# A change to a kernel

A Trainium2 kernel in raw Bass. Each change is traced through the code before it is run; then its result is given, and at the end why.

## The inputs

From the reference program:

~~~python
kernel_name = 'mk_conv_attn_hybrid_d4_conv_nchw128_9806b4'
~~~

The reference program's inputs, by name, type and shape:

~~~text
x: float32 [4, 128, 64, 64]
L0_conv_w_value: float32 [128, 128]
L0_conv_b_value: float32 [128]
L0_conv_w_off: float32 [128, 256]
L0_conv_b_off: float32 [256]
L0_conv_w_out: float32 [128, 128]
L0_conv_b_out: float32 [128]
L0_conv_bn_gamma: float32 [128]
L0_conv_bn_beta: float32 [128]
L0_conv_bn_mean: float32 [128]
L0_conv_bn_var: float32 [128]
L1_conv_lin1_w: float32 [128, 128]
L1_conv_lin1_b: float32 [128]
L1_conv_dw_w: float32 [128, 1, 3, 3]
L1_conv_dw_b: float32 [128]
L1_conv_fc_in_w: float32 [128, 32]
L1_conv_mam_in_w: float32 [2, 32, 257]
L1_conv_mam_conv_w: float32 [2, 192, 4]
L1_conv_mam_conv_b: float32 [2, 192]
L1_conv_mam_dt_bias: float32 [2, 1]
L1_conv_mam_A_log: float32 [2, 1]
L1_conv_mam_D: float32 [2, 1]
L1_conv_mam_norm_w: float32 [2, 64]
L1_conv_mam_out_w: float32 [2, 64, 32]
L1_conv_fc_out_w: float32 [32, 128]
L1_conv_bn_g: float32 [128]
L1_conv_bn_b: float32 [128]
L1_conv_conv4_w: float32 [128, 128]
L1_conv_conv4_b: float32 [128]
L2_attn_theta_attn: float32 [8]
L2_attn_phi_ffn: float32 [8]
L2_attn_w1: float32 [2048, 8]
L2_attn_b1: float32 [2048]
L2_attn_w2: float32 [128, 2048]
L2_attn_b2: float32 [128]
L2_attn_gamma1: float32 [128]
L2_attn_beta1: float32 [128]
L2_attn_gamma2: float32 [128]
L2_attn_beta2: float32 [128]
L2_ffn_router_w: float32 [128, 8]
L2_ffn_router_b: float32 [8]
L2_ffn_expert_w: float32 [8, 128, 128]
L2_ffn_expert_b: float32 [8, 128]
L3_attn_W1: float32 [256, 16]
L3_attn_b1: float32 [16]
L3_attn_w2: float32 [16, 1]
L3_attn_b2: float32 [1]
L3_ffn_router_w: float32 [128, 8]
L3_ffn_router_b: float32 [8]
L3_ffn_expert_w: float32 [8, 128, 128]
L3_ffn_expert_b: float32 [8, 128]
~~~

## The kernel

This version passes the check below. Parts that the changes do not touch are left out, as marked.

~~~python
from contextlib import ExitStack, contextmanager
import numpy as np
import concourse.bass as bass
from concourse import mybir
F32 = mybir.dt.float32
BF16 = mybir.dt.bfloat16
I32 = mybir.dt.int32
ACT = mybir.ActivationFunctionType
ALU = mybir.AluOpType
AX = mybir.AxisListType
P = 128
NB, HH, WW = 4, 64, 64
# ... lines 13 to 36 left out
    before = p[:, None] <= p[None, :]
# ... lines 38 to 47 left out
def stage_semaphores(nc, tag):
    used = []
    def sem(name):
        used.append(nc.alloc_semaphore(tag + name))
        nc.gpsimd.sem_inc(used[-1], 1)
# ... lines 53 to 63 left out
def deform_layer(nc, d, X, C, near, far_flag):
# ... lines 65 to 70 left out
    with stage_semaphores(nc, tag) as sem, ExitStack() as ctx:
# ... lines 72 to 144 left out
        def _(v):
# ... lines 146 to 156 left out
            with v.Fori(0, NB) as b:
# ... lines 158 to 180 left out
                v.sem_inc(om_ready, 1)
# ... lines 182 to 219 left out
            if near:
                end = Chain(v, vector_end)
                end(v.tensor_reduce(RM1[:, :], RMX[:, :], AX.X, ALU.max))
                v.sem_inc(reach_ready, 1)
# ... lines 224 to 276 left out
        def _(t):
            t.wait_ge(loaded, 1 + 16 * n_loads)
            t.wait_ge(cleared, 1 + 3)
            t.sem_inc(mm_done, 2)
# ... lines 281 to 679 left out
TT = NB * NT
GT = 8
GW = GT * P
NG = TT // GT
# ... lines 684 to 733 left out
                            v.bn_stats(N.stats[:, bass.ds((i * 8 + r * 4 + k) * 6, 6)], tp[:, r, k * P:(k + 1) * P])
                        v.tensor_copy(T[:, bass.ds(i * 2 * BANK + r * BANK, BANK)], tp[:, r, :]).then_inc(stored, 1)
                v.wait_ge(stored, 1 + TT // 4)
                N.vector(v, Chain(v, chain), var_ready, std_ready)
            @block.scalar
            def _(a):
                N.scalar(a, var_ready, std_ready)
def quantum_layer(nc, d, T, C, N):
    nf = 2048 // P
    with stage_semaphores(nc, "qa_") as sem, ExitStack() as ctx:
        def sb(name, shape, dt=F32):
            return ctx.enter_context(nc.sbuf_tensor("qa_" + name, shape, dt))
        V = sb("x1", [P, TT * P])
        Q9 = sb("q_and_one", [P, TT * 9 + 36])
        q9 = Q9[:, 0:TT * 9].rearrange("p (t k) -> p t k", k=9)
        U, A, KR, CS = (sb(n, [P, 2, GW]) for n in ("normed", "angle", "turns", "cosine"))
        QT = sb("q_T", [P, 2, BANK])
        W1S, W1T = sb("w1_b1", [P, nf, 32]), sb("w1_T", [P, nf // 4, P])
        W2S, W2T = V[:, 0:nf * P], sb("w2_T", [P, nf, P])
        FS = A
        TH8, PH8, CP8, PK8 = (sb(n, [P, 8]) for n in ("theta", "phi", "cos_phi", "phi_turns"))
        G1, B1, G2, B2R = (sb(n, [P, P]) for n in ("gamma1", "beta1", "gamma2", "beta2"))
        B2 = sb("b2", [P, 1])
        QS = sb("q_block", [P, 2, 4, 4, 32])
        hp = ctx.enter_context(nc.psum_tensor("qa_hidden", [P, 4, BANK], F32))
        fo = ctx.enter_context(nc.psum_tensor("qa_out", [P, 2, BANK], F32))
        qp, fp = (ctx.enter_context(nc.psum_tensor("qa_" + n, [P, BANK], F32)) for n in ("q_turned", "out_turned"))
        cleared, loaded, w_turned, w_stored, weights_ready = sem("cleared"), sem("loaded"), sem("w_turned"), sem("w_stored"), sem("weights_ready")
        with nc.Block() as block:
            @block.sync
            def _(sp):
                def load(dst, src):
                    sp.dma_start(dst, src, allow_slow_non_contiguous=True).then_inc(loaded, 16)
                load(W2S, d["L2_attn_w2"])
                sp.wait_ge(cleared, 1 + 1)
                load(W1S[:, :, 0:8], d["L2_attn_w1"].rearrange("(n p) k -> p n k", p=P))
                load(W1S[:, :, 8:9], d["L2_attn_b1"].rearrange("(n p a) -> p n a", p=P, a=1))
                load(B2[:, :], d["L2_attn_b2"].rearrange("(c a) -> c a", a=1))
                load(TH8[:, :], d["L2_attn_theta_attn"].partition_broadcast(P))
                load(PH8[:, :], d["L2_attn_phi_ffn"].partition_broadcast(P))
                for dst, n in ((G1, "gamma1"), (B1, "beta1"), (G2, "gamma2"), (B2R, "beta2")):
                    load(dst[:, :], d["L2_attn_" + n].partition_broadcast(P))
                sp.wait_ge(loaded, 1 + 160)
            @block.gpsimd
            def _(pool):
                pool.memset(W1S[:, :, :], 0.0).then_inc(cleared, 1)
                pool.memset(Q9[:, TT * 9:], 0.0).then_inc(cleared, 1)
                pool.memset(QS[:, :, :, :, :], 0.0).then_inc(cleared, 1)
            @block.tensor
            def _(t):
                t.wait_ge(loaded, 1 + 160)
                for i in range(nf // 4):
                    if i >= 2:
                        t.wait_ge(w_stored, 1 + 2 * (i - 1))
                    for k in range(4):
                        t.transpose(hp[:, i % 2, k * P:(k + 1) * P], W2S[:, (4 * i + k) * P:(4 * i + k + 1) * P], C["ident"])
                    last = t.transpose(hp[:, 2 + i % 2, 0:P], W1S[:, 4 * i:4 * i + 4, :].rearrange("p a b -> p (a b)"), C["ident"])
                    last.then_inc(w_turned, 1)
            @block.vector
            def _(v):
                v.wait_ge(loaded, 1 + 160)
                ch = Chain(v, weights_ready)
                v.tensor_scalar(TH8[:, :], TH8[:, :], INV2PI, 0.25, ALU.mult, ALU.add)
                ch(v.tensor_scalar(PH8[:, :], PH8[:, :], INV2PI, 0.25, ALU.mult, ALU.add))
                ch(v.tensor_scalar(PK8[:, :], PH8[:, :], ROUND, ROUND, ALU.add, ALU.subtract))
                ch(v.tensor_tensor(PH8[:, :], PH8[:, :], PK8[:, :], ALU.subtract))
                v.memset(q9[:, :, 8:9], 1.0)
                for i in range(nf // 4):
                    v.wait_ge(w_turned, 1 + i + 1)
                    v.tensor_copy(W2T[:, 4 * i:4 * i + 4, :].rearrange("p a b -> p (a b)"), hp[:, i % 2, :]).then_inc(w_stored, 1)
                    v.tensor_copy(W1T[:, i, :], hp[:, 2 + i % 2, 0:P]).then_inc(w_stored, 1)
            @block.scalar
            def _(a):
                a.wait_ge(weights_ready, 1 + 3)
                a.activation(CP8[:, :], PH8[:, :], ACT.Sin, scale=TWOPI)
        u_ready, r_ready, cs_ready, cp_ready, cp_step, v_ready, chain, va, sa = (
            sem(n) for n in ("u_ready", "angle_ready", "cosine_ready", "products_ready", "product_step", "v_ready", "vector_angle", "var1", "std1"))
        c2, c2s = sem("vector_norm1"), sem("v_sum")
        with nc.Block() as block:
            @block.scalar
# ... lines 814 to 821 stand in the diff
                    for r in range(2):
                        a.wait_ge(r_ready, 1 + i * 2 + r + 1)
                        a.activation(CS[:, r, :], A[:, r, :], ACT.Sin, scale=TWOPI).then_inc(cs_ready, 1)
                N.scalar(a, va, sa)
            @block.gpsimd
            def _(pool):
                with pool.Fori(0, NG // 2) as i:
                    for r in range(2):
                        pool.wait_ge(cs_ready, 1 + i * 2 + r + 1)
                        c = CS[:, r, :].rearrange("p (a k) -> p a k", k=8)
                        for k in range(1, 8):
                            last = pool.tensor_tensor(c[:, :, k], c[:, :, k], c[:, :, k - 1], ALU.mult)
                            if k < 7:
                                last.then_inc(cp_step, 1)
                                pool.wait_ge(cp_step, 1 + (i * 2 + r) * 6 + k)
# ... lines 837 to 842 stand in the diff
                        v.wait_ge(u_ready, 1 + i * 2 + r + 1)
                        ch(v.scalar_tensor_tensor(A[:, r, :].rearrange("p (a k) -> p a k", k=8), U[:, r, :].rearrange("p (a k) -> p a k", k=8), INV2PI,
                                                  TH8[:, :].unsqueeze(1).to_broadcast([P, GW // 8, 8]), ALU.mult, ALU.add))
                        ch(v.tensor_scalar(KR[:, r, :], A[:, r, :], ROUND, ROUND, ALU.add, ALU.subtract))
                        v.tensor_tensor(A[:, r, :], A[:, r, :], KR[:, r, :], ALU.subtract).then_inc(r_ready, 1)
                    for r in range(2):
                        n = i * 2 + r
                        v.wait_ge(cp_ready, 1 + n + 1)
                        u, c = (z[:, r, :].rearrange("p (a k) -> p a k", k=8) for z in (U, CS))
                        w = V[:, bass.ds(n * GW, GW)].rearrange("p (a k) -> p a k", k=8)
                        v.tensor_tensor(w[:, :, 0:1], u[:, :, 0:1], c[:, :, 7:8], ALU.add)
                        v.tensor_tensor(w[:, :, 1:8], u[:, :, 1:8], c[:, :, 1:8], ALU.add).then_inc(c2s, 1)
                        v.wait_ge(c2s, 1 + n + 1)
# ... lines 856 to 862 stand in the diff
        with nc.Block() as block:
# ... lines 864 to 871 stand in the diff
                a.wait_ge(qr, 1 + 1)
# ... lines 873 to 878 stand in the diff
                        u = U[:, r, :].rearrange("p (t c) -> p t c", c=P)
                        w = V[:, bass.ds(n * GW, GW)].rearrange("p (t c) -> p t c", c=P)
                        v.wait_ge(w_ready, 1 + n + 1)
                        v.tensor_tensor(u, u, G1[:, :].unsqueeze(1).to_broadcast([P, GT, P]), ALU.mult).then_inc(g_step, 1)
                        v.wait_ge(g_step, 1 + 2 * n + 1)
# ... lines 884 to 890 stand in the diff
                v.wait_ge(qs_ready, 1 + 1)
                v.tensor_tensor(q9[:, :, 0:8], KQ.rearrange("p (t k) -> p t k", k=8), CP8[:, :].unsqueeze(1).to_broadcast([P, TT, 8]), ALU.mult)
        qb_ready, qt_turned, qt_ready, h_ready, ha, hv, fo_ready, fs_ready, ft_ready, v2_ready, c4, vb, sb_ = (
            sem(n) for n in ("q_copied", "q_turned", "q_T_ready", "hidden", "hidden_by_scalar", "hidden_by_vector", "ffn_out", "ffn_stored", "ffn_turned", "x1_ffn", "vector_norm2", "var2", "std2"))
        vsum = sem("x1_sum")
        UNITS = TT // 4
        UN_ = 4
        NQ = nf // 4
        def hidden_rows(s_, g):
            return (KR, U)[s_ % 2][:, g // 2, g % 2 * BANK:g % 2 * BANK + BANK]
        with nc.Block() as block:
            @block.gpsimd
            def _(pool):
                def copy(m, r):
                    for g in range(4):
                        last = pool.tensor_copy(QS[:, r, :, g, 0:9], Q9[:, bass.ds(m * 36, 36)].rearrange("p (t k) -> p t k", k=9))
                    last.then_inc(qb_ready, 1)
                copy(0, 0)
                with pool.Fori(0, UNITS // 2) as turn:
                    i = turn * 2
                    for r in range(2):
                        pool.wait_ge(qt_turned, 1 + i + r)
                        copy(i + r + 1, (r + 1) % 2)
            @block.tensor
            def _(t):
                def turn_q(m, r):
                    t.wait_ge(qb_ready, 1 + m + 1)
                    t.wait_ge(qt_ready, 1 + m)
                    for k in range(4):
                        last = t.transpose(qp[:, k * P:(k + 1) * P], QS[:, r, k, :, :].rearrange("p g c -> p (g c)"), C["ident"])
                    last.then_inc(qt_turned, 1)
                def second(i, s_):
                    r, q = s_ // NQ, s_ % NQ
                    t.wait_ge(ha, 1 + i * 2 * NQ + 2 * s_ + 2)
                    t.wait_ge(hv, 1 + i * 2 * NQ + 2 * s_ + 2)
                    if q == 0:
                        t.wait_ge(fs_ready, 1 + i + max(r - 1, 0))
                    for g in range(4):
                        last = t.matmul(fo[:, r % 2, :], W2T[:, 4 * q + g, :], hidden_rows(s_, g), start=q == 0 and g == 0, stop=q == NQ - 1 and g == 3)
                    if q == NQ - 1:
                        last.then_inc(fo_ready, 1)
                def turn_out(i, r):
                    t.wait_ge(fs_ready, 1 + i + r + 1)
                    t.wait_ge(v2_ready, 1 + i + r)
                    for k in range(4):
                        last = t.transpose(fp[:, k * P:(k + 1) * P], FS[:, r % 2, k * P:(k + 1) * P], C["ident"])
                    last.then_inc(ft_ready, 1)
                turn_q(0, 0)
                with t.Fori(0, UNITS // UN_) as turn:
                    i = turn * UN_
                    for s_ in range(UN_ * NQ):
                        r, q = s_ // NQ, s_ % NQ
                        if q == 0:
                            t.wait_ge(qt_ready, 1 + i + r + 1)
                        t.wait_ge(ha, 1 + i * 2 * NQ + 2 * s_)
                        t.wait_ge(hv, 1 + i * 2 * NQ + 2 * s_)
                        for g in range(4):
                            t.matmul(hp[:, g, :], W1T[32 * g:32 * g + 9, q, :], QT[32 * g:32 * g + 9, r % 2, :], start=True, stop=True, tile_position=(32 * g, 0)).then_inc(h_ready, 1)
                        if s_:
                            second(i, s_ - 1)
                        if q == 1 and r:
                            turn_out(i, r - 1)
                        if q == 2:
                            turn_q(i + r + 1, (r + 1) % 2)
                    second(i, UN_ * NQ - 1)
                    turn_out(i, UN_ - 1)
            @block.scalar
            def _(a):
                def store_q(m, r):
                    a.wait_ge(qt_turned, 1 + m + 1)
                    a.activation(QT[:, r, :], qp[:, :], ACT.Copy).then_inc(qt_ready, 1)
                def store_out(i, r):
                    a.wait_ge(fo_ready, 1 + i + r + 1)
                    a.activation(FS[:, r % 2, 0:BANK], fo[:, r % 2, :], ACT.Identity, bias=B2[:, 0:1]).then_inc(fs_ready, 1)
                store_q(0, 0)
                with a.Fori(0, UNITS // UN_) as turn:
                    i = turn * UN_
                    for s_ in range(UN_ * NQ):
                        r, q = s_ // NQ, s_ % NQ
                        for g in (0, 2):
                            a.wait_ge(h_ready, 1 + i * nf + s_ * 4 + g + 1)
                            a.activation(hidden_rows(s_, g), hp[:, g, :], ACT.Relu).then_inc(ha, 1)
                        if q == 0 and r:
                            store_out(i, r - 1)
                        if q == 2:
                            store_q(i + r + 1, (r + 1) % 2)
                    store_out(i, UN_ - 1)
                N.scalar(a, vb, sb_)
            @block.vector
            def _(v):
                def add_out(i, r):
                    n, at = i + r, bass.ds(i * BANK + r * BANK, BANK)
                    v.wait_ge(ft_ready, 1 + n + 1)
                    v.tensor_tensor(V[:, at], V[:, at], fp[:, :], ALU.add).then_inc(vsum, 1)
                    v.wait_ge(vsum, 1 + n + 1)
                    for k in range(4):
                        last = v.bn_stats(N.stats[:, bass.ds(i * 24 + (r * 4 + k) * 6, 6)], V[:, bass.ds(i * BANK + (r * 4 + k) * P, P)])
                    last.then_inc(v2_ready, 1)
                with v.Fori(0, UNITS // UN_) as turn:
                    i = turn * UN_
                    for s_ in range(UN_ * NQ):
                        r, q = s_ // NQ, s_ % NQ
                        for g in (1, 3):
                            v.wait_ge(h_ready, 1 + i * nf + s_ * 4 + g + 1)
                            v.tensor_scalar(hidden_rows(s_, g), hp[:, g, :], 0.0, None, ALU.max).then_inc(hv, 1)
                        if q == 1 and r:
                            add_out(i, r - 1)
                    add_out(i, UN_ - 1)
                v.wait_ge(v2_ready, 1 + UNITS)
                N.vector(v, Chain(v, c4), vb, sb_)
        w5, g5, x5, c5, vc, sc = (sem(n) for n in ("out_normed", "out_step", "out_added", "vector_norm3", "var3", "std3"))
        with nc.Block() as block:
# ... lines 1003 to 1016 stand in the diff
                        ch = Chain(v, g5, n * 3)
                        u = U[:, r, :].rearrange("p (t c) -> p t c", c=P)
                        w = T[:, bass.ds(n * GW, GW)]
                        v.wait_ge(w5, 1 + n + 1)
                        ch(v.tensor_tensor(u, u, G2[:, :].unsqueeze(1).to_broadcast([P, GT, P]), ALU.mult))
                        ch(v.tensor_tensor(u, u, B2R[:, :].unsqueeze(1).to_broadcast([P, GT, P]), ALU.add))
                        ch(v.tensor_tensor(w, w, U[:, r, :], ALU.add))
# ... lines 1024 to 1030 stand in the diff
def moe_layer(nc, d, T, C, N, tag, last_norm):
    with stage_semaphores(nc, tag) as sem, ExitStack() as ctx:
        def sb(name, shape, dt=F32):
            return ctx.enter_context(nc.sbuf_tensor(tag + name, shape, dt))
        UT = sb("normed_T", [P, TT * P])
        UN, UB = sb("normed", [P, 2, BANK]), sb("normed_T_block", [P, 2, BANK])
        RW, RB, EW = sb("router_w", [P, EX]), sb("router_b", [P, EX]), sb("expert_w", [P, EX, P])
        EB, EH, ER = sb("expert_b", [3, EX * P]), sb("expert_b_part", [3, EX * P], BF16), sb("expert_b_parts", [3, EX * P], BF16)
        ON = sb("ones", [3, P], BF16)
        LG, S1, S2, TMP = (sb(n, [P, TT * EX]) for n in ("logits", "first", "second", "scratch"))
        M1, M2, F1 = (sb(n, [P, TT]) for n in ("max1", "max2", "pick"))
        PRD, HS, RD = sb("weighted", [P, 2, EX * P]), sb("half_sum", [P, 2, EX * P // 2]), sb("moe_out", [P, 2, P])
        lg3, s13, s23, tm3 = (z[:, :].rearrange("p (t e) -> p t e", e=EX) for z in (LG, S1, S2, TMP))
        up = ctx.enter_context(nc.psum_tensor(tag + "turned", [P, 2, BANK], F32))
        lp = ctx.enter_context(nc.psum_tensor(tag + "logit_sums", [P, 2, BANK], F32))
        ep = ctx.enter_context(nc.psum_tensor(tag + "experts", [P, 2, 2, BANK], F32))
        loaded, prep, un_ready, turned, ub_ready, lp_ready, lg_ready, kept = (
            sem(n) for n in ("loaded", "bias_parts", "un_ready", "turned", "ut_ready", "logits", "logits_ready", "ut_kept"))
        with nc.Block() as block:
            @block.sync
            def _(sp):
                for dst, src in ((RW[:, :], d[tag + "router_w"]), (RB[:, :], d[tag + "router_b"].partition_broadcast(P)),
                                 (EW[:, :, :], d[tag + "expert_w"].rearrange("e d c -> d e c")),
                                 (EB[:, :], d[tag + "expert_b"].rearrange("e c -> (e c)").partition_broadcast(3))):
                    sp.dma_start(dst, src).then_inc(loaded, 16)
                sp.wait_ge(loaded, 1 + 64)
            @block.scalar
            def _(a):
                with a.Fori(0, TT // 8) as i:
                    for r in range(2):
                        a.wait_ge(turned, 1 + i * 2)
                        for k in range(4):
                            last = N.apply(a, UN[:, r, k * P:(k + 1) * P], T[:, bass.ds((i * 2 + r) * BANK + k * P, P)], (i * 2 + r) * 4, k)
                        last.then_inc(un_ready, 1)
            @block.tensor
            def _(t):
                t.wait_ge(loaded, 1 + 64)
                with t.Fori(0, TT // 8) as i:
                    for r in range(2):
                        n = i * 2 + r
                        t.wait_ge(un_ready, 1 + n + 1)
                        for k in range(4):
                            last = t.transpose(up[:, r, k * P:(k + 1) * P], UN[:, r, k * P:(k + 1) * P], C["ident"])
                        last.then_inc(turned, 1)
                    for r in range(2):
                        n = i * 2 + r
                        t.wait_ge(ub_ready, 1 + n + 1)
                        for k in range(4):
                            last = t.matmul(lp[:, r, k * EX:(k + 1) * EX], UB[:, r, k * P:(k + 1) * P], RW[:, :], start=True, stop=True)
                        last.then_inc(lp_ready, 1)
            @block.gpsimd
            def _(pool):
                with pool.Fori(0, TT // 8) as i:
                    for r in range(2):
                        pool.wait_ge(ub_ready, 1 + i * 2 + r + 1)
                        pool.tensor_copy(UT[:, bass.ds((i * 2 + r) * BANK, BANK)], UB[:, r, :]).then_inc(kept, 1)
            @block.vector
            def _(v):
                v.wait_ge(loaded, 1 + 64)
                ch = Chain(v, prep)
                v.memset(ON[:, :], 1.0)
                ch(v.tensor_copy(EH[:, :], EB[:, :]))
                ch(v.tensor_scalar(ER[:, :], EH[:, :], C["ident"][0:3, 0:1], None, ALU.mult))
                for k in (1, 2):
                    ch(v.tensor_tensor(EB[:, :], EB[:, :], EH[:, :], ALU.subtract))
                    ch(v.tensor_copy(EH[:, :], EB[:, :]))
                    ch(v.scalar_tensor_tensor(ER[:, :], EH[:, :], C["ident"][0:3, k:k + 1], ER[:, :], ALU.mult, ALU.add))
                with v.Fori(0, TT // 8) as i:
                    for r in range(2):
                        n = i * 2 + r
                        v.wait_ge(turned, 1 + n + 1)
                        v.wait_ge(kept, 1 + i * 2)
                        v.wait_ge(lp_ready, 1 + i * 2)
                        v.tensor_copy(UB[:, r, :], up[:, r, :]).then_inc(ub_ready, 1)
                    for r in range(2):
                        n = i * 2 + r
                        v.wait_ge(lp_ready, 1 + n + 1)
                        v.tensor_tensor(LG[:, bass.ds(n * 4 * EX, 4 * EX)].rearrange("p (t e) -> p t e", e=EX), lp[:, r, 0:4 * EX].rearrange("p (t e) -> p t e", e=EX),
                                        RB[:, :].unsqueeze(1).to_broadcast([P, 4, EX]), ALU.add).then_inc(lg_ready, 1)
        chain, diff_ready, e_ready, gates = sem("gate_steps"), sem("gate_diff"), sem("gate_exp"), sem("gates_ready")
# ... lines 1111 to 1203 left out
def additive_attention_layer(nc, d, T, C, N):
    tag = "aa_"
    with stage_semaphores(nc, tag) as sem, ExitStack() as ctx:
# ... lines 1207 to 1231 left out
        with nc.Block() as block:
# ... lines 1233 to 1314 left out
            def _(t):
# ... lines 1316 to 1318 left out
                t.sem_inc(th_used, NR // 4)
# ... lines 1320 to 1511 left out
~~~

## The check

Each version is built for the chip and then run in the instruction-level simulator with its race detector on. The run must end, and the outputs must be finite and agree with the reference within bounds. A version can fail by a data race, a semaphore race, a deadlock, NaN or inf, wrong values, a read of memory that it has not written, or a refusal by the build. The simulator fills memory that was never written with NaN and refuses most reads of bytes that still belong to an earlier tile.

## Change 1, to the kernel above

~~~diff
--- before.py
+++ after.py
@@ -814,8 +814,8 @@
             def _(a):
                 a.activation(CS[:, 0, 0:1], CP8[:, 0:1], ACT.Sin)
                 with a.Fori(0, NG // 2) as i:
-                    a.wait_ge(v_ready, 1 + i * 2)
-                    for r in range(2):
+                    for r in range(2):
+                        a.wait_ge(v_ready, 1 + 1 + i * 2 + r)
                         for k in range(GT):
                             last = N.apply(a, U[:, r, k * P:(k + 1) * P], T[:, bass.ds((i * 2 + r) * GW + k * P, P)], (i * 2 + r) * GT, k)
                         last.then_inc(u_ready, 1)
@@ -837,6 +837,7 @@
                         last.then_inc(cp_ready, 1)
             @block.vector
             def _(v):
+                v.sem_inc(v_ready, 2)
                 with v.Fori(0, NG // 2) as i:
                     ch = Chain(v, chain, i * 4)
                     for r in range(2):
@@ -856,7 +857,7 @@
                         for k in range(GT):
                             last = v.bn_stats(N.stats[:, bass.ds((n * GT + k) * 6, 6)], V[:, bass.ds(n * GW + k * P, P)])
                         last.then_inc(v_ready, 1)
-                v.wait_ge(v_ready, 1 + NG)
+                v.wait_ge(v_ready, 1 + 2 + NG)
                 N.vector(v, Chain(v, c2), va, sa)
         w_ready, x1_ready, g_step, qr, qk, qs_ready = (sem(n) for n in ("w_ready", "x1_ready", "scaled", "q_angle", "q_turns", "q_sine"))
         CQ, KQ = CS[:, :, :].rearrange("p a n -> p (a n)")[:, 0:TT * 8], A[:, :, :].rearrange("p a n -> p (a n)")[:, 0:TT * 8]
@@ -864,8 +865,8 @@
             @block.scalar
             def _(a):
                 with a.Fori(0, NG // 2) as i:
-                    a.wait_ge(x1_ready, 1 + i * 2)
-                    for r in range(2):
+                    for r in range(2):
+                        a.wait_ge(x1_ready, 1 + 1 + i * 2 + r)
                         for k in range(GT):
                             last = N.apply(a, U[:, r, k * P:(k + 1) * P], V[:, bass.ds((i * 2 + r) * GW + k * P, P)], (i * 2 + r) * GT, k)
                         last.then_inc(w_ready, 1)
@@ -873,6 +874,7 @@
                 a.activation(KQ, CQ, ACT.Sin, scale=TWOPI).then_inc(qs_ready, 1)
             @block.vector
             def _(v):
+                v.sem_inc(x1_ready, 2)
                 with v.Fori(0, NG // 2) as i:
                     for r in range(2):
                         n = i * 2 + r
@@ -884,7 +886,7 @@
                         v.tensor_tensor(w, u, B1[:, :].unsqueeze(1).to_broadcast([P, GT, P]), ALU.add).then_inc(g_step, 1)
                         v.wait_ge(g_step, 1 + 2 * n + 2)
                         v.tensor_scalar(CQ[:, bass.ds(n * GT * 8, GT * 8)].rearrange("p (t k) -> p t k", k=8), w[:, :, 0:8], INV2PI, 0.25, ALU.mult, ALU.add).then_inc(x1_ready, 1)
-                v.wait_ge(x1_ready, 1 + NG)
+                v.wait_ge(x1_ready, 1 + 2 + NG)
                 v.tensor_scalar(KQ, CQ, ROUND, ROUND, ALU.add, ALU.subtract).then_inc(qk, 1)
                 v.wait_ge(qk, 1 + 1)
                 v.tensor_tensor(CQ, CQ, KQ, ALU.subtract).then_inc(qr, 1)
@@ -1003,14 +1005,15 @@
             @block.scalar
             def _(a):
                 with a.Fori(0, NG // 2) as i:
-                    a.wait_ge(x5, 1 + i * 2)
-                    for r in range(2):
+                    for r in range(2):
+                        a.wait_ge(x5, 1 + 1 + i * 2 + r)
                         for k in range(GT):
                             last = N.apply(a, U[:, r, k * P:(k + 1) * P], V[:, bass.ds((i * 2 + r) * GW + k * P, P)], (i * 2 + r) * GT, k)
                         last.then_inc(w5, 1)
                 N.scalar(a, vc, sc)
             @block.vector
             def _(v):
+                v.sem_inc(x5, 2)
                 with v.Fori(0, NG // 2) as i:
                     for r in range(2):
                         n = i * 2 + r
@@ -1024,7 +1027,7 @@
                         for k in range(GT):
                             last = v.bn_stats(N.stats[:, bass.ds((n * GT + k) * 6, 6)], T[:, bass.ds(n * GW + k * P, P)])
                         last.then_inc(x5, 1)
-                v.wait_ge(x5, 1 + NG)
+                v.wait_ge(x5, 1 + 2 + NG)
                 N.vector(v, Chain(v, c5), vc, sc)
 EX = 8
 BIG = 1.0e30
~~~

### Trace

1. Hunks in order.
 - Block 2 of `quantum_layer`, scalar: `a.wait_ge(v_ready, 1 + i * 2)`, once per trip, becomes `1 + 1 + i * 2 + r`, once per slot. It guards `U[:, r]`.
 - Block 2, vector: `v.sem_inc(v_ready, 2)` is added as the first instruction, and the closing wait becomes `1 + 2 + NG`.
 - Block 3: the same on `x1_ready`, in scalar wait, vector `sem_inc` and final wait.
 - Block 5: the same on `x5`.
 - No buffer, shape, bank or operand changes.

2. The constants. `NB * HH * WW / P` = 4·64·64/128 gives TT = 128, if `NT` is 32 (its line is left out). Then NG = 128/8 = 16, the loops make 8 trips, and units n = 2i + r run from 0 to 15.

3. The arithmetic of `v_ready`, with both starting increments landed. `nc.gpsimd.sem_inc(used[-1], 1)` gives 1 and the new line makes 3.
 - Unit 0 waits for 2 and unit 1 for 3; both pass at once and their slots are fresh.
 - Unit 2 (i=1, r=0) waits for 4, so one completed unit, which is unit 0, the previous user of slot 0.
 - Unit 3 waits for 5, so units 0 and 1.
 - Unit 8 waits for 10, which is 7 units, the last being unit 6.
 - Unit 15 waits for 17, which is 14 units, the last being unit 13.
 - The closing wait is 19 = 3 + 16.
 Each wait names the right predecessor and no count is out of reach.

4. Does block 2 reuse `U[:, r]` too soon? The vector last reads U in two `tensor_tensor` adds. The second carries `then_inc(c2s, 1)`, and `v.wait_ge(c2s, 1 + n + 1)` precedes the `bn_stats` whose last one increments `v_ready`. The scalar engine may now fill slot 0 of the next trip while the vector works on slot 1, but those are disjoint halves of U. The source T is not written in this block by the printed lines. No overlap is found.

5. Do A, KR and CS suffer? `A[:, r]` of trip i+1 is written by the vector after `cp_ready` of trip i, which follows `cs_ready`, which follows the Sin that read A. CS of trip i+1 is rewritten by the scalar after `r_ready`, which the vector raises in program order after its waits on `c2s` for trip i. Those chains do not go through the altered wait.

6. Block 3 data. The scalar reads V at unit n and writes U; the vector scales U, waits on `g_step`, writes V at unit n, waits for `g_step` at 1 + 2n + 2, then fills CQ and increments `x1_ready`. By then the last reader of `U[:, r]` is done. The scalar's next read is V at another unit. This closes.

7. Block 5 data. `Chain` steps hold the multiply, add and residual add before `bn_stats`; U's last read is the residual add, ahead of the `x5` increment. The body of `Chain` is left out, but its use with `g5, n * 3` fits three steps per unit. V is only read and T only written by the vector. No overlap.

8. Deadlock? The scalar's first wait for 2 needs the vector's `sem_inc`, which stands before any vector wait in the block. In block 2 the scalar then raises `u_ready` twice and goes on to `r_ready`, as the vector expects. No cycle forms.

9. The starting increments themselves. Two engines now raise `v_ready` before anything else: gpsimd by 1, through `sem()`, issued between the blocks, and the vector by 2, as the first line inside the block. What orders them? The Trainium skill states that engines run their own instruction streams in parallel and synchronize only through semaphores. The vector waits on nothing before `v.sem_inc(v_ready, 2)`. The gpsimd increments come after the previous block's end, so a join at that end would not order them with the vector's first line in the next block. No printed line makes an entry join.

10. How did the earlier code stand without such an order? The scalar's first wait was for 1 on `v_ready`, which only gpsimd could supply, since the vector raised `v_ready` only after `u_ready`, and the scalar raised `u_ready` only after that wait. So gpsimd's increment always came first. `sem("u_ready")` is created before `v_ready`, so gpsimd raised `u_ready` by then as well. The handshake rested on the base of 1. In `deform_layer`, `t.sem_inc(mm_done, 2)` comes after `t.wait_ge(cleared, 1 + 3)`. If `cleared` is raised by gpsimd inside that block, as in `quantum_layer` (the lines are left out), the bias there is ordered behind the gpsimd increments.

11. The new code without that order. If the vector goes first, `v_ready` is 2 and the wait of unit 0 for 2 is met by the vector alone. If gpsimd goes first, the value is 1 and then 3, and the wait is met by both. So one wait can be satisfied by different increments. The guarantee is then lost downstream: with `u_ready` not yet raised by gpsimd, the vector's wait for 2 on it could be met by two scalar increments instead of the base and one.

12. The same in blocks 3 and 5. `x1_ready` and `x5` are raised by gpsimd just before their blocks and by the vector as its first instruction there, and the scalar's first wait is again for 2. In block 5 `w5` is also created before `x5`, and its ordering rested on the old `x5` wait for 1. All three sites share the weakness.

13. Weighing. Slot counts, data order and termination all hold. What remains is the pair of unordered increments on `v_ready`, first met in block 2, which a checker of semaphore ordering should report even when timing makes the values right. The residual doubt is whether entering a block joins all engines, which no printed line shows. The forecast is a semaphore race on `v_ready`, with a clean pass as the alternative.

Verdict before the run: it fails with a semaphore race (chance of passing: 36 in 100).

### Result

The version failed with a semaphore race.

~~~text
SemaphoreRace: DVE (I-6515) increments semaphore 138:qa_out_added from 3 to 4 and is not ordered after Activation (I-16264)'s wait for it >= 3, which can be met by Pool (I-6117) (incremented it to 3) and also by this update: on hardware the wait may pass after either.
~~~

## Trying a fix

Step 12, resting on steps 9 to 11, found it. `out_added` is `x5`: Pool's base increment gives 3, the scalar wait for 3 belongs to unit 1, and DVE's 3 to 4 is unit 0's `then_inc(x5, 1)`, not ordered after that base.

~~~diff
--- before.py
+++ after.py
@@ -838,4 +838,5 @@
             @block.vector
             def _(v):
+                v.wait_ge(v_ready, 1)
                 v.sem_inc(v_ready, 2)
                 with v.Fori(0, NG // 2) as i:
@@ -875,4 +876,5 @@
             @block.vector
             def _(v):
+                v.wait_ge(x1_ready, 1)
                 v.sem_inc(x1_ready, 2)
                 with v.Fori(0, NG // 2) as i:
@@ -1014,4 +1016,5 @@
             @block.vector
             def _(v):
+                v.wait_ge(x5, 1)
                 v.sem_inc(x5, 2)
                 with v.Fori(0, NG // 2) as i:
~~~

Only Pool can meet each new wait for 1, so the added 2 always takes the count from 1 to 3. The scalar wait for 2 then implies both, and every later vector increment follows everything counted. Slot waits and the final 3 + NG stay unchanged. No cycle arises, since Pool raises the base before the block. A hidden data overlap in a left-out helper is the remaining risk, judged small. Chance of passing: 90 in 100.

The patched version passed the check.

The run confirms that the three added waits clear the race; the patched version was not run on a chip. The patch cures `x5` and keeps every slot-by-slot wait. No run tested a hunk alone. By the code, the pair that the message reports was already ordered on `v_ready` and `x1_ready`; there the added waits only put the vector's 2 after Pool's base. "Step 12 [...] found it" is too much: that step named the unordered starting increments, which all three sites have, not the reported pair, which is unordered in block 5 alone.

## Why change 1 failed

Unit 0's wait for 2 needs no Pool increment. The next wait's count can therefore come from the vector's 2 and Pool's 1 or, with Pool late, from the vector's 2 and unit 0's 1. The rule, where engine instructions and no DMA raise the semaphore: an increment that a wait did not count must be ordered after that wait or after the increments that it counted, unless it is too little to stand in for one of those, as Pool's 1 is for the vector's 2. Before the change, block 5's first wait was for 1, which Pool alone could meet, since the vector's increments follow `w5`, which follows that wait.

By the printed counts, a late Pool base only delays: 4 still needs a finished unit and the closing 19 needs everything. Only the checker's objection is shown; no chip run is.

Blocks 2 and 3 had unit 0's increment ordered after Pool's base already. Unit 0's `v_ready` increment follows Pool's `cp_ready`. Its `x1_ready` increment follows a wait for 2 on `g_step`, which needs Pool's `g_step` base, issued after the `x1_ready` base. In block 5 `g5` is created before `x5`, so its steps give no such order.

The trace in hindsight. Steps 9 and 12 found half of it: Pool's base and the vector's 2 are unordered. The reported pair was missed: it is unit 1's wait and the unit 0 increment.

Step 11, "So one wait can be satisfied by different increments": false for the wait it names, unit 0's wait for 2, because the vector's 2 is always needed and enough and Pool's 1 is too little.

Step 11, "could be met by two scalar increments": false. A second one needs `v_ready` at 3, hence Pool's base, which Pool issues after its `u_ready` base.

Step 12, "All three sites share the weakness": true of the unordered starting increments, but false of the reported pair. It is false for block 2, where the vector waits on `cp_ready` before raising `v_ready`, and false for block 3, where the wait on `g_step` orders Pool's base first.

Step 13, "first met in block 2": true of the unordered starting increments, but false of the reported pair; the message names `qa_out_added`, which is block 5's semaphore.

Step 10's `deform_layer` remark rests on left-out lines. The failing run settles the entry-join doubt for block 5: the patched version supplies the missing order with a wait.

To carry over. When a starting credit is added from a second engine to a semaphore whose base another engine supplies and that no DMA raises, list for each early wait every set of increments that reaches its value, and check that each increment a set leaves out is ordered after that wait or after the increments in the set, or is too little to stand in for one of them.
